# A change to a kernel

A Trainium2 kernel in raw Bass. Each change is traced through the code before it is run; then its result is given, and at the end why.

## The inputs

From the reference program:

~~~python
kernel_name = 'mk_decoder_preln_d2_seqx_r8_962f89'
~~~

The reference program's inputs, by name, type and shape:

~~~text
x: float32 [16, 64, 128]
ctx_1024: float32 [16, 64, 128]
mask_Bx1x1xS2_fk0: float32 [16, 1, 1, 64]
L0_attn_Wq: float32 [128, 128]
L0_attn_Wk: float32 [32, 128]
L0_attn_Wv: float32 [32, 128]
L0_attn_Wp: float32 [128, 128]
L0_attn_q_gain: float32 [16]
L0_xattn_Wq: float32 [128, 128]
L0_xattn_bq: float32 [128]
L0_xattn_Wk: float32 [128, 128]
L0_xattn_bk: float32 [128]
L0_xattn_Wv: float32 [128, 128]
L0_xattn_bv: float32 [128]
L0_xattn_Wo: float32 [128, 128]
L0_xattn_bo: float32 [128]
L0_ffn_gate_w: float32 [128, 8]
L0_ffn_w1: float32 [8, 128, 512]
L0_ffn_w2: float32 [8, 512, 128]
L0_ffn_w3: float32 [8, 128, 512]
L1_attn_Wqk_w: float32 [256, 128]
L1_attn_Wqk_b: float32 [256]
L1_attn_Wv_w: float32 [128, 128]
L1_attn_Wv_b: float32 [128]
L1_attn_Wn_w: float32 [16, 128]
L1_attn_Wn_b: float32 [16]
L1_attn_Wo_w: float32 [128, 128]
L1_attn_Wo_b: float32 [128]
L1_ffn_w1: float32 [128, 512]
L1_ffn_b1: float32 [512]
L1_ffn_w2: float32 [512, 128]
L1_ffn_b2: float32 [128]
~~~

## The kernel

This version passes the check below. Parts that the changes do not touch are left out, as marked.

~~~python
from contextlib import ExitStack
import numpy as np
import concourse.bass as bass
from concourse import mybir
F32 = mybir.dt.float32
BF16 = mybir.dt.bfloat16
I32 = mybir.dt.int32
ALU = mybir.AluOpType
ACT = mybir.ActivationFunctionType
X = mybir.AxisListType.X
P = 128
D = 128
BATCH, SEQ = 16, 64
NT = BATCH * SEQ // P
NQ = NT // 2
H, HD, NG, NR = 16, 8, 4, 4
# ... lines 17 to 19 left out
MAGIC = 1.5 * 2.0 ** 23
LN_EPS = 1e-5
RMS_EPS = float(np.finfo(np.float32).eps)
AUG = HD + 1
OW = H * AUG
# ... lines 25 to 27 left out
DEEP = 3
# ... lines 29 to 40 left out
JOBS = [(j[0], int(j[1])) for j in (
# ... lines 42 to 58 left out
OUT_BANK = {"A": "AC", "B": "AC", "D": "Op"}
def stages():
    st = {}
    def add(name, i, engine, cost, after, bank=None, emptied_by=()):
        st[name, i] = (engine, cost, [a for a in after if a and a[1] >= 0], bank, emptied_by)
    where = {j: n for n, j in enumerate(JOBS)}
    a_jobs, d_jobs = ([n for n, (L, _) in enumerate(JOBS) if L == k] for k in "AD")
    for n, (L, t) in enumerate(JOBS):
        def before(name, n=n):
            return name, n - DEEP
        A, masked = L == "A", L != "D"
        k = a_jobs.index(n) if A else 0
        x_from = {"A": None, "B": ("update", where["A", t]), "D": ("comb", t)}[L]
# ... lines 72 to 74 left out
        add("front", n, "vector", 1.68 if A else 0.38, [("rstd", n), before("xT"), k >= 4 and ("rotB", a_jobs[k - 4])])
        add("xT", n, "tensor", 0.1, [("front", n), before("proj"), before("projv")], "Mp", [("xTin", n)])
        add("xTin", n, "scalar", 0.32, [("xT", n), before("proj"), before("projv")])
        filled = n > 0 and ("turn" if JOBS[n - 1][0] == "A" else "proj", n - 1)
        if A:
            add("proj", n, "tensor", 0.1, [("xTin", n), k >= 4 and ("values", a_jobs[k - 4])], "Mp", [("qkvout", n)])
            add("qkvout", n, "scalar", 0.72, [("proj", n), k >= 2 and ("rotB", a_jobs[k - 2])])
            add("rotA", n, "vector", 0.57, [("qkvout", n)])
# ... lines 83 to 85 left out
        else:
            add("bias", n, "pool", 0.45, [("front", n), ("params", 0)])
            add("proj", n, "tensor", 0.45 if L == "B" else 0.9, [("xTin", n), filled], "Qp", [("take", n)])
        if L == "D":
            add("projv", n, "tensor", 0.22, [("proj", n), before("values")], "Mp", [("add", n)])
            add("add", n, "vector", 0.34, [("projv", n)])
            add("nexp", n, "scalar", 0.3, [("add", n), d_jobs.index(n) >= 4 and ("norm", d_jobs[d_jobs.index(n) - 4])])
        add("take", n, "scalar", {"A": 1.45, "B": 0.66, "D": 3.46}[L],
            [("turn" if A else "proj", n), before("scores"), before("again")])
        add("scores", n, "tensor", {"A": 1.34, "B": 0.8, "D": 1.05}[L],
            [("take", n), L == "B" and ("tkin", 2 * (t // 4)), L == "B" and ("tkin", 2 * (t // 4) + 1)], "Sp", [("shift", n)])
        add("shift", n, "vector", 1.33 if masked else 1.25, [("scores", n), before("values"), before("maxT")])
        if masked:
            add("maxT", n, "tensor", 0.22, [("shift", n)], "Mp", [("qadd", n)])
# ... lines 100 to 113 stand in the diff
        add("tk", i, "tensor", 1.6, [("textin", i // 2 * 2), ("textin", i // 2 * 2 + 1), ("params", 0)], f"FU{i % 2}", [("tkin", i)])
        add("tkin", i, "scalar", 2.84, [("tk", i)])
        add("tv", i, "tensor", 0.45, [("textin", i), ("params", 0)], "Mp", [("tvin", i)])
        add("tvin", i, "vector", 0.45, [("tv", i)])
    add("params", 0, "vector", 0.2, [("front", where["A", 1])])
    add("tnorm", 0, "pool", 1.75, [("tsum", 0)])
    add("tnorm2", 0, "vector", 0.45, [("tnorm", 0)])
    for i in range(NQ):
        add("text", i, "tensor", 0.25, [], "Mp", [("textin", i)])
        add("textin", i, "scalar", 0.42, [("text", i)])
        add("tn", i, "vector", 0.5, [("tnorm2", 0), ("tnT", i - 1)])
        add("tnT", i, "tensor", 0.22, [("tn", i)], "Mp", [("tnin", i)])
        add("tnin", i, "scalar", 0.42, [("tnT", i)])
    for q in range(NQ):
        add("pstats", q, "vector", 1.0, [("update", where["B", 2 * q + i]) for i in range(2)])
        add("prstd", q, "pool", 0.74, [("pstats", q)])
        add("pnorm", q, "vector", 0.65, [("prstd", q)])
        add("pT", q, "tensor", 0.22, [("pnorm", q)], "Qp", [("pTin", q)])
        add("pTin", q, "scalar", 0.42, [("pT", q), ("logits", q - 2)])
# ... lines 133 to 147 left out
    for u in range(UNITS):
        g = UNIT[u][0]
        add("W", u, "sp", 0.8, [("table", g), ("down", u - WB)])
        add("X", u, "sp", 0.8, [("table", g)] + [("scat", i) for i in range(2 * NT) if GROUP[i // 2] == g] + [("xgT", u - WB)])
        add("xgT", u, "tensor", 0.1, [("X", u)], "Mp", [("xgTin", u)])
# ... lines 153 to 188 left out
    for name, i in sorted(st):
# ... lines 190 to 192 left out
    for s in st:
        st[s][2][:] = [a for a in st[s][2] if a in st]
    return st, turn_of
def plan():
    st, turn_of = stages()
    followers, path = {}, {}
    for s, (_, _, after, _, _) in st.items():
        for a in after:
            followers.setdefault(a, []).append(s)
    missing = {s: len(followers.get(s, ())) for s in st}
    stack = [s for s in st if not missing[s]]
    while stack:
        s = stack.pop()
        path[s] = st[s][1] + LATENCY[st[s][0]] + LANDING.get(s[0], 0.0) + max((path[f] for f in followers.get(s, ())), default=0.0)
        for a in st[s][2]:
# ... lines 208 to 210 left out
    urgency = {s: path[s] + URGENCY.get(s[0], 0) for s in st}
# ... lines 212 to 214 left out
    missing = {s: len(st[s][2]) for s in st}
    for s in st:
        if not missing[s]:
            ready[st[s][0]].append(s)
    free_at = {"vector": 12.0, "scalar": 6.0, "tensor": 13.0, "pool": 9.0, "sp": 9.0}
    full, empties = {}, {}
    waiting = set(turn_of.values()) | set(turn_of)
    for s, (_, _, _, bank, emptied_by) in st.items():
# ... lines 223 to 229 stand in the diff
        for event in sorted(e for e in events if e[0] == now):
            events.remove(event)
            s = event[2]
            if not s:
                continue
            for filler in empties.get(s, ()):
                for bank in banks(filler):
                    full[bank] -= 1
            for f in followers.get(s, ()):
                missing[f] -= 1
                if not missing[f]:
                    ready[st[f][0]].append(f)
        for e in engines:
            can = [s for s in ready[e] if not any(full.get(k) for k in banks(s)) and turn_of.get(s) not in waiting] if free_at[e] <= now else []
            if can:
# ... lines 245 to 248 left out
                if st[s][3]:
                    for bank in banks(s):
                        full[bank] = len(st[s][4])
                free_at[e] = now + st[s][1]
                events += [(free_at[e], 1, ()), (free_at[e] + LATENCY[e] + LANDING.get(s[0], 0.0), 0, s)]
    assert sum(s in st for o in order.values() for s in o) == len(st)
    return order
def build(nc, d, out):
    ctx = ExitStack()
    with ctx:
        def sb(name, shape, dt=F32):
            return ctx.enter_context(nc.sbuf_tensor(name, shape, dt))
        def sem(name):
            return ctx.enter_context(nc.semaphore(name))
# ... lines 263 to 276 left out
        ident, emask = const(P), const(4)
# ... lines 278 to 284 left out
        params = sb("params", [P, d["params"].shape[1]])
        param = carve(params)
        w_out, b_out = {}, {}
        w_q, w_k, w_v, b_q, b_k, b_v = {}, {}, {}, {}, {}, {}
        for L, n in (("B", D), ("D", D + H)):
# ... lines 290 to 303 left out
        alphas = sb("alphas", [P, 4])
        inv_alphas = sb("inv_alphas", [P, 4])
        alpha20 = sb("alpha20", [P, 20])
        cgain, sgain = sb("cgain", [P, 20, HD]), sb("sgain", [P, 20, HD])
# ... lines 308 to 311 left out
        textv = sb("textv", [P, NT, H, AUG])
# ... lines 313 to 319 left out
        small = sb("small", [P, 4])
# ... lines 321 to 323 left out
        xnT = sb("xnT", [P, DEEP, P])
        xintT = sb("xintT", [P, DEEP, P], BF16)
        qkv = sb("qkv", [P, 2, 160])
        vn = sb("vn", [P, DEEP, D + H])
        sq = sb("sq", [P, 2, 20, HD])
# ... lines 329 to 331 left out
        qn, m1, m2 = (sb(n, [P, 20, HD]) for n in ("qn", "m1", "m2"))
        gav = sb("gav", [P, 4, 1])
        qkpad = sb("qkpad", [P, 2, 24, 16])
        mpad = sb("mpad", [P, 2, H, 16])
        vtok = sb("vtok", [P, 4, NG, AUG])
        qT = sb("qT", [P, DEEP, 2, P])
        keys = sb("keys", [P, DEEP, 2, 4, P])
        pT = sb("pT", [P, DEEP, H, 64])
        rden = sb("rden", [P, H])
# ... lines 341 to 347 stand in the diff
        xall = sb("xall", [P, NT, D])
        xallT = sb("xallT", [P, 2, 2, P])
        xg = sb("xg", [P, WB, D])
        xgT = sb("xgT", [P, 2, P])
        th = sb("th", [P, NB, 256])
# ... lines 353 to 372 left out
        mult = by_group("mult", lambda n, _: [P, 2, n], shared=False)
# ... lines 374 to 388 left out
        ha, hi_, hn, g0, g1, hd = (shared[:, 1024 * i:1024 * i + 1024].rearrange("p (k n) -> p k n", k=2) for i in range(6))
        fo = sb("fo", [P, 2 * D])
        hq = sb("hq", [P, FC, 256])
        b1x = sb("b1x", [P, FC])
        quarter = sb("quarter", [P, 1])
# ... lines 394 to 402 stand in the diff
        scattered = [sem(f"scattered{g}") for g in range(NGRP)]
        gathered = [sem(f"gathered{t}") for t in range(NT)]
        stored = sem("stored")
        before_ready, cleared = sem("before_ready"), sem("cleared")
        presets, step, pool_step = sem("presets_done"), sem("dve_step"), sem("pool_step")
        wabs_ready, alpha_mm, tern_ready = sem("wabs_ready"), sem("alpha_mm"), sem("tern_ready")
        tsum_ready, tnorm_ready, tn_ready = sem("tsum_ready"), sem("tnorm_ready"), sem("tn_ready")
        mask_loaded, tk_mm, tk_in, tv_mm, tv_in = (sem(n) for n in ("mask_loaded", "tk_mm", "tk_in", "tv_mm", "tv_in"))
# ... lines 411 to 417 stand in the diff
        Z = {n: sem("Z_" + n) for n in "b1_ready var_ready rstd_ready xn_ready xT_mm xT_in h_mm h_in node_ready f_ready gelu_ready mixed hq_ready out_mm fin".split()}
        kind = [L for L, _ in JOBS]
        tile = [t for _, t in JOBS]
        order = plan()
        def nth(n, kinds):
            return sum(k in kinds for k in kind[:n])
# ... lines 424 to 426 left out
        block = ctx.enter_context(nc.Block())
        @block.sync
        def _(sp):
            sp.dma_start(params_a[:, :], d["params_a"]).then_inc(dma_param_a, 16)
            sp.dma_start(text[:, :, :], d["ctx"].rearrange("(t p) n -> p t n", p=P)).then_inc(dma_text, 16)
            sp.dma_start(params[:, :], d["params"]).then_inc(dma_param, 16)
            sp.dma_start(mask_row[:, :], d["mask"]).then_inc(mask_loaded, 16)
            sp.wait_ge(presets, PRESETS)
            for g in range(NGRP):
                sp.dma_start(d["xg"][g].rearrange("(p c r) n -> p c (r n)", p=P, c=2 * max(SIZE)),
                             zeros[:, :].unsqueeze(1).to_broadcast([P, 2 * max(SIZE), 512])).then_inc(cleared, 16)
# ... lines 438 to 465 left out
        def _(pool):
# ... lines 467 to 474 left out
            nc.gpsimd.memset(qkpad[:, :, 16:24, AUG:AUG + 1], -1.0).then_inc(presets, 1)
# ... lines 476 to 487 left out
            def add_out_bias(n):
# ... lines 489 to 491 left out
                nc.gpsimd.tensor_tensor(x[:, t, :], x[:, t, :], b_out[kind[n]], ALU.add).then_inc(S["biased"], 1)
# ... lines 493 to 518 left out
            def rms_power(n):
                i = nth(n, "A")
                pool.wait_ge(S["rms_ready"], i + 1)
                power(rms[:, i % 2, 1, :], rms[:, i % 2, 0, :], minus_half).then_inc(S["rms_in"], 1)
# ... lines 523 to 543 left out
        def _(pe):
            mm, tr = nc.tensor.matmul, nc.tensor.transpose
            reader = {}
            def fill(bank, *readers):
                for r in reader.get(bank, ()):
                    pe.wait_ge(*r)
                reader[bank] = readers
# ... lines 551 to 554 left out
            mm(Mp[:, 0:4], ones[:, :], wabs[:, :], start=True, stop=True).then_inc(alpha_mm, 1)
# ... lines 556 to 576 left out
            def turn_rows(u):
                pe.wait_ge(xg_loaded[u % WB], 16 * (u // WB + 1))
                fill("Mp", (C["xgT_in"], u + 1))
                tr(Mp[:, 0:P], xg[:, u % WB, :], ident).then_inc(C["xgT_mm"], 1)
            def rank(g):
                fill("Mp", (C["rank_took"], g + 1))
# ... lines 583 to 585 left out
                mm(Mp[:, 0:n], before_b[:, :], hot_b[g][:, :], start=True, stop=False, skip_group_check=True)
                for s_ in range(1, SIZE[g]):
                    mm(Mp[:, s_ * E:n], ones_b[:, :], hot_b[g][:, 0:n - s_ * E], start=False, stop=s_ == SIZE[g] - 1,
                       skip_group_check=True)
                for t in range(SIZE[g]):
                    ins = mm(Mp[:, n:n + E], ones_b[:, :], hot_b[g][:, t * E:t * E + E], start=t == 0, stop=t == SIZE[g] - 1,
                             skip_group_check=True)
                ins.then_inc(C["rank_mm"], 1)
            def turn_x(n):
                fill("Mp", (S["xT_in"], n + 1))
                pe.wait_ge(S["xn_ready"], n + 1)
                if kind[n] == "A":
                    ins = tr(Mp[:, 0:P], xint[:, n % DEEP, :], ident)
                else:
                    ins = tr(Mp[:, 0:P], xn[:, n % DEEP, :], ident)
                ins.then_inc(S["xT_mm"], 1)
            def project(n):
                L, b = kind[n], n % DEEP
                pe.wait_ge(S["xT_in"], n + 1)
                if L == "A":
                    if n == 0:
                        pe.wait_ge(tern_ready, 3)
                    fill("Mp", (S["qkv_in"], nth(n, "A") + 1))
                    mm(Mp[:, 0:192], xintT[:, b, :], tern[:, 0:192], start=True, stop=True).then_inc(S["proj_mm"], 1)
                    return
                fill("Qp", (S["took"], n + 1))
                pe.wait_ge(dma_param, 16)
                for c in range(2):
                    ins = mm(Qp[:, c * P:c * P + P], w_q[L][:, c * P:c * P + P], xnT[:, b, :], start=True, stop=True)
                if L == "D":
                    for c in range(2):
                        ins = mm(Qp[:, 256 + c * P:256 + c * P + P], w_k[L][:, c * P:c * P + P], xnT[:, b, :],
                                 start=True, stop=True)
                ins.then_inc(S["proj_mm"], 1)
# ... lines 620 to 626 stand in the diff
                pe.wait_ge(text_in, 2 * half + 2)
                pe.wait_ge(dma_param, 16)
                pe.wait_ge(mask_loaded, 16)
                mm(FU[:, c, :], w_k["B"][:, c * P:c * P + P],
                   textT[:, 4 * half:4 * half + 4, :].rearrange("p t n -> p (t n)"), start=True, stop=False)
                mm(FU[:, c, :], mask_row[0:1, 0:P], mask_row[0:1, P + 512 * half:P + 512 * half + 512], start=False, stop=True)\
                    .then_inc(tk_mm, 1)
            def text_values(i):
                fill("Mp", (tv_in, i + 1))
                pe.wait_ge(text_in, i + 1)
                pe.wait_ge(dma_param, 16)
                for j in range(2):
                    ins = mm(Mp[:, j * P:j * P + P], textT[:, 2 * i + j, :], w_v["B"], start=True, stop=True)
                ins.then_inc(tv_mm, 1)
            def turn(n):
                b = n % DEEP
                fill("Qp", (S["took"], n + 1))
                pe.wait_ge(S["rotated"], nth(n, "A") + 1)
                for c in range(3):
                    ins = tr(Qp[:, c * P:c * P + P], qkpad[:, nth(n, "A") % 2, 8 * c:8 * c + 8, :].rearrange("p s c -> p (s c)"), ident)
                ins.then_inc(S["turn_mm"], 1)
            def key(n, c):
                if kind[n] == "B":
                    return keyT[:, c, :, tile[n] * P:tile[n] * P + P]
                return keys[:, n % DEEP, 0 if kind[n] == "A" else c, :, :]
            def by_query(n, first):
                b = n % DEEP
                for c in range(2):
                    for a in range(2):
                        o = slice(64 * a, 64 * a + 64)
                        for r in range(2):
                            rows = slice(64 * r, 64 * r + 64)
                            ins = mm(Sp2[o, r, 256 * c:256 * c + 256], qT[rows, b, c, o], key(n, c)[rows, :, o],
                                     start=first, stop=True, skip_group_check=not first)
                return ins
            def by_key(n, bank, first):
                b = n % DEEP
                for c in range(2):
                    for e in range(4):
                        for a in range(2):
                            o = slice(64 * a, 64 * a + 64)
                            for r in range(2):
                                rows = slice(64 * r, 64 * r + 64)
                                at = 64 * (4 * c + e)
                                ins = mm(bank[o, r, at:at + 64], key(n, c)[rows, e, o], qT[rows, b, c, o],
                                         start=first, stop=True, skip_group_check=not first)
                return ins
            def masked_out(bank, table):
                for c in range(2):
                    mm(bank[:, c, :], identb[:, :], table[:, :].unsqueeze(1).to_broadcast([P, 8, 64]), start=True, stop=False,
                       skip_group_check=True)
            Sp2 = Sp[:, :].rearrange("p (c n) -> p c n", c=2)
            def scores(n):
                L = kind[n]
                fill("Sp", (S["shifted"], n + 1))
# ... lines 682 to 684 left out
                if L == "B":
# ... lines 686 to 688 left out
            def turn_max(n):
                i = nth(n, "AB")
                fill("Mp", (S["q_shifted"], i + 1))
                pe.wait_ge(S["shifted"], n + 1)
                for c in range(2):
                    ins = tr(Mp[:, c * P:c * P + P], mpad[:, i % 2, 8 * c:8 * c + 8, :].rearrange("p s c -> p (s c)"), ident)
                ins.then_inc(S["maxT_mm"], 1)
            def scores_again(n):
                i = nth(n, "AB")
                for c in range(2):
                    fill(f"FU{c}", (S["exps_ready"], i + 1))
                if kind[n] == "A":
                    masked_out(FU, causalT_b)
                pe.wait_ge(S["q_shifted"], i + 1)
                by_key(n, FU, kind[n] != "A").then_inc(S["again_mm"], 1)
# ... lines 704 to 709 stand in the diff
                else:
                    pe.wait_ge(S["exps_ready"], nth(n, "AB") + 1)
                if L == "A":
                    pe.wait_ge(S["qkv_in"], nth(n, "A") + 1)
# ... lines 714 to 727 stand in the diff
                fill(name, (S["yT_in"], n + 1))
                if kind[n] == "A":
                    pe.wait_ge(S["quantised"], nth(n, "A") + 1)
                    ins = tr(bank[:, 0:P], yint[:, b, :], ident)
                else:
                    pe.wait_ge(S["normed"], n + 1)
                    ins = tr(bank[:, 0:P], y[:, b, :, :].rearrange("p h c -> p (h c)"), ident)
                ins.then_inc(S["yT_mm"], 1)
            def project_out(n):
                b = n % DEEP
                bank, name = out_bank(n)
                fill(name, (S["x_updated"], n + 1))
                pe.wait_ge(S["yT_in"], n + 1)
                if kind[n] == "A":
                    ins = mm(bank[:, 0:D], yintT[:, b, :], tern[:, 192:320], start=True, stop=True)
                else:
                    ins = mm(bank[:, 0:D], yT[:, b, :], w_out[kind[n]], start=True, stop=True)
                ins.then_inc(S["out_mm"], 1)
            def turn_two(bank, name, src, signal, *readers):
                fill(name, *readers)
                for i in range(2):
                    ins = tr(bank[:, i * P:i * P + P], src[:, i, :], ident)
# ... lines 750 to 759 left out
            def logits(q):
                fill("Mp", (C["lg_in"], q + 1))
                pe.wait_ge(C["xT_in"], q + 1)
                for i in range(2):
                    ins = mm(Mp[:, E * i:E * i + E], xallT[:, q % 2, i, :], gate_w, start=True, stop=True)
# ... lines 765 to 768 left out
            def similarity(p):
                fill("Mp", (G["pick_ready"], p + 1))
                pe.wait_ge(G["xT_in"], p + 1)
                pe.wait_ge(tn_in, NQ)
                for i in range(2):
                    for half in range(2):
                        c = slice(64 * half, 64 * half + 64)
                        ins = mm(Mp[c, 64 * i:64 * i + 64], xzT[:, i, c], tnormT[:, 2 * p + i, c], start=True, stop=True)
# ... lines 777 to 780 left out
            def get_rows(p):
                fill("Op", (G["x_updated"], p + 1))
                pe.wait_ge(G["pickT_in"], p + 1)
                for i in range(2):
                    ins = mm(Op[:, P * i:P * i + P], pickT[:, i, :], text[:, 2 * p + i, :], start=True, stop=True)
# ... lines 786 to 789 left out
            def hidden(k):
                def piece(p):
                    bank, name = ((Qp, "Qp"), (Mp, "Mp"))[k]
                    fill(name, (Z["h_in"], 2 * p + k + 1))
                    pe.wait_ge(Z["xT_in"], p + 1)
                    for i in range(2):
                        c = 2 * k + i
                        ins = mm(bank[:, 256 * i:256 * i + 256], f_w1[:, c * P:c * P + P],
# ... lines 798 to 800 left out
            def last_out(p):
                fill("Mp", (Z["fin"], p + 1))
                pe.wait_ge(Z["hq_ready"], 2 * p + 2)
                for i in range(2):
                    for c in range(FC):
                        ins = mm(Mp[:, P * i:P * i + P], hq[:, c, P * i:P * i + P], f_w2[:, c, :],
# ... lines 807 to 813 stand in the diff
            for stage, i in order["tensor"]:
                pieces[stage](i)
        @block.scalar
        def _(act):
            act.dma_start(x[:, :, :], d["x"].rearrange("(t p) n -> p t n", p=P)).then_inc(dma_x, 16)
            act.dma_start(consts[:, :], d["consts"]).then_inc(dma_const, 16)
            def copy(o, i):
                return nc.scalar.activation(o, i, ACT.Copy)
            def copy_two(o, bank):
                return copy(o.rearrange("p t n -> p (t n)"), bank[:, 0:256])
            def unit_out(u):
# ... lines 825 to 827 left out
                nc.scalar.activation(th[:, u % NB, :], FU[:, u % 2, 0:256], ACT.Tanh, scale=0.5)
                copy(uu[:, u % NB, :], FU[:, u % 2, 256:512]).then_inc(C["u_in"], 1)
            def x_turned(n):
                b = n % DEEP
                act.wait_ge(S["xT_mm"], n + 1)
                if n >= DEEP:
                    act.wait_ge(S["proj_mm"], n - DEEP + 1)
                    act.wait_ge(S["projv_mm"], nth(n - DEEP + 1, "D"))
                if kind[n] == "A":
                    nc.scalar.activation(xintT[:, b, :], Mp[:, 0:P], ACT.Copy, bias=-MAGIC).then_inc(S["xT_in"], 1)
                else:
                    copy(xnT[:, b, :], Mp[:, 0:P]).then_inc(S["xT_in"], 1)
            def qkv_out(n):
                i = nth(n, "A")
                act.wait_ge(S["proj_mm"], n + 1)
                if i >= 2:
                    act.wait_ge(S["rotated"], i - 1)
                if i >= 4:
                    act.wait_ge(S["pv_mm"], [m for m in range(n) if kind[m] == "A"][i - 4] + 1)
                nc.scalar.activation(sq[:, i % 2, :, :].rearrange("p s c -> p (s c)"), Mp[:, 0:160], ACT.Square)
                copy(qkv[:, i % 2, :], Mp[:, 0:160])
                nc.scalar.activation(vtok[:, i % 4, :, 0:HD], Mp[:, 160:192].rearrange("p (g c) -> p g c", c=HD), ACT.Copy,
                                     scale=gav[:, i % 4, :]).then_inc(S["qkv_in"], 1)
            def decay(n):
                i = nth(n, "D")
                act.wait_ge(S["added"], i + 1)
                if i >= 4:
                    act.wait_ge(S["normed"], [m for m in range(n) if kind[m] == "D"][i - 4] + 1)
                nc.scalar.activation(nexp[:, i % 4, :], vn[:, n % DEEP, D:D + H], ACT.Exp, scale=-1.0).then_inc(S["n_in"], 1)
            def take(n):
                L, b = kind[n], n % DEEP
                if L == "A":
                    act.wait_ge(S["turn_mm"], nth(n, "A") + 1)
                else:
                    act.wait_ge(S["proj_mm"], n + 1)
                if n >= DEEP:
                    act.wait_ge(S["scores_mm"], n - DEEP + 1)
                    act.wait_ge(S["again_mm"], nth(n - DEEP + 1, "AB"))
                if L == "A":
                    copy(qT[:, b, :, :].rearrange("p c n -> p (c n)"), Qp[:, 0:256])
                    for e in range(4):
                        ins = nc.scalar.activation(keys[:, b, 0, e, :], Qp[:, 256:384], ACT.Copy, scale=emask[:, e:e + 1])
                    ins.then_inc(S["took"], 1)
                    return
                for c in range(2):
                    ins = nc.scalar.activation(qT[:, b, c, :], Qp[:, c * P:c * P + P], ACT.Identity, bias=b_q[L][:, c:c + 1])
                if L == "D":
                    for c in range(2):
                        for e in range(4):
                            ins = nc.scalar.activation(keys[:, b, c, e, :], Qp[:, 256 + c * P:256 + c * P + P], ACT.Identity,
                                                       bias=b_k[L][:, c, e:e + 1], scale=emask[:, e:e + 1])
                ins.then_inc(S["took"], 1)
            def text_keys_in(i):
                half, c = divmod(i, 2)
                act.wait_ge(tk_mm, i + 1)
                for e in range(4):
                    ins = nc.scalar.activation(keyT[:, c, e, 512 * half:512 * half + 512], FU[:, c, :], ACT.Identity,
                                               bias=b_k["B"][:, c, e:e + 1], scale=emask[:, e:e + 1])
                ins.then_inc(tk_in, 1)
            def exps(n):
                i = nth(n, "AB")
                act.wait_ge(S["again_mm"], i + 1)
                if n >= DEEP:
                    act.wait_ge(S["pv_mm"], n - DEEP + 1)
                nc.scalar.activation(pT[:, n % DEEP, :, :].rearrange("p h q -> p (h q)"), FU[:, :, :].rearrange("p c n -> p (c n)"),
                                     ACT.Exp, scale=SCALE).then_inc(S["exps_ready"], 1)
            def y_turned(n):
                b = n % DEEP
# ... lines 896 to 905 stand in the diff
            def tnorm_turned(i):
                act.wait_ge(tn_mm, i + 1)
                copy_two(tnormT[:, 2 * i:2 * i + 2, :], Mp).then_inc(tn_in, 1)
            def quarter_turned(q):
                act.wait_ge(C["xT_mm"], q + 1)
# ... lines 911 to 917 left out
            def rows_turned(u):
# ... lines 919 to 921 left out
                copy(xgT[:, u % 2, :], Mp[:, 0:P]).then_inc(C["xgT_in"], 1)
            def save_rows(u):
# ... lines 924 to 926 left out
                copy(ys[:, u % WB, :], AC[:, 0:P]).then_inc(C["y_saved"], 1)
# ... lines 928 to 961 left out
            pieces = dict(xTin=x_turned, qkvout=qkv_out, take=take, exps=exps, nexp=decay, tkin=text_keys_in,
                          yTin=y_turned,
# ... lines 964 to 969 left out
        def _(dve):
            v = nc.vector
            count = [0]
            def link(ins):
                count[0] += 1
                ins.then_inc(step, 1)
                dve.wait_ge(step, count[0])
# ... lines 977 to 987 left out
            def quantise(src, g, inv, o):
                link(v.tensor_reduce(small[:, 0:1], src, X, ALU.max, apply_absolute_value=True))
                link(v.tensor_scalar(g, small[:, 0:1], 1e-8, 1.0 / 127.0, ALU.max, ALU.mult))
                link(v.reciprocal(inv, g))
                return v.tensor_scalar(o, src, inv, MAGIC, ALU.mult, ALU.add)
# ... lines 993 to 997 left out
            v.tensor_reduce(wabs[:, 3:4], w_p, X, ALU.add, apply_absolute_value=True).then_inc(wabs_ready, 1)
            def job_stats(n):
                L, t = kind[n], tile[n]
                if L == "B":
                    dve.wait_ge(S["x_updated"], job("A", t) + 1)
                if L == "D":
                    dve.wait_ge(C["x_updated"], t + 1)
# ... lines 1005 to 1014 left out
            v.tensor_copy(identb[:, :], ident).then_inc(tern_ready, 1)
# ... lines 1016 to 1031 left out
            for i, (a, b) in enumerate(parts + ((192, 320),)):
                src = w_qkv[:, a:b] if i < 3 else w_p
# ... lines 1034 to 1036 left out
            v.tensor_scalar(tern[:, :], tq[:, :], MAGIC, None, ALU.subtract).then_inc(tern_ready, 1)
# ... lines 1038 to 1052 left out
            def rotate_a(n):
                i = nth(n, "A")
                b = i % 2
                dve.wait_ge(S["qkv_in"], i + 1)
                if i:
                    dve.wait_ge(S["rms_ready"], i)
                if i >= 2:
                    dve.wait_ge(S["rms_in"], i - 1)
                link(v.tensor_reduce(rr[:, :], sq[:, b, :, :], X, ALU.add))
                v.scalar_tensor_tensor(rms[:, b, 0, :], rr[:, :], 1.0 / HD, e_of[:, i % 4, :], ALU.mult, ALU.add)\
                    .then_inc(S["rms_ready"], 1)
            def rotate_b(n):
                i = nth(n, "A")
                b = i % 2
                dve.wait_ge(S["rms_in"], i + 1)
                if i:
                    dve.wait_ge(S["rotated"], i)
# ... lines 1070 to 1078 left out
                v.tensor_tensor(qkpad[:, b, 16:24, 0:HD].rearrange("p (u g) c -> p u g c", u=2),
                                m1[:, 16:20, :].unsqueeze(1).to_broadcast([P, 2, NG, HD]),
                                m2[:, 16:20, :].unsqueeze(1).to_broadcast([P, 2, NG, HD]), ALU.add).then_inc(S["rotated"], 1)
            def add_bias(n):
                dve.wait_ge(S["projv_mm"], nth(n, "D") + 1)
                if n >= DEEP:
                    dve.wait_ge(S["pv_mm"], n - DEEP + 1)
                    if kind[n - DEEP] == "D":
                        dve.wait_ge(S["n_in"], nth(n - DEEP + 1, "D"))
                v.tensor_tensor(vn[:, n % DEEP, :], Mp[:, 0:D + H], b_v["D"], ALU.add).then_inc(S["added"], 1)
            def text_values_in(i):
                dve.wait_ge(tv_mm, i + 1)
                v.tensor_tensor(textv[:, 2 * i:2 * i + 2, :, 0:HD], Mp[:, 0:256].rearrange("p (t h c) -> p t h c", t=2, c=HD),
                                b_v["B"].rearrange("p (h c) -> p h c", c=HD).unsqueeze(1).to_broadcast([P, 2, H, HD]), ALU.add)\
                    .then_inc(tv_in, 1)
            def shift(n):
                dve.wait_ge(S["scores_mm"], n + 1)
                sc = Sp[:, :].rearrange("p (h k) -> p h k", h=H)
                if kind[n] == "D":
                    if n >= DEEP:
                        dve.wait_ge(S["pv_mm"], n - DEEP + 1)
                    v.tensor_tensor(pT[:, n % DEEP, :, :], sc, causalT.unsqueeze(1).to_broadcast([P, H, 64]), ALU.mult)\
                        .then_inc(S["shifted"], 1)
                    return
                i = nth(n, "AB")
                if i >= 2:
                    dve.wait_ge(S["maxT_mm"], i - 1)
                for r in range(2):
                    at = mpad[:, i % 2, :, AUG].rearrange("p (c r e) -> p c r e", c=2, r=2)
                    ins = v.tensor_reduce(at[:, :, r, :], sc[:, 8 * r:8 * r + 8, :].rearrange("p (c e) k -> p c e k", c=2), X, ALU.max)
                ins.then_inc(S["shifted"], 1)
            def shift_queries(n):
                i = nth(n, "AB")
                dve.wait_ge(S["maxT_mm"], i + 1)
                dve.wait_ge(S["took"], n + 1)
                q = qT[:, n % DEEP, :, :].rearrange("p c n -> p (c n)")
                v.tensor_tensor(q, q, Mp[:, 0:256], ALU.add).then_inc(S["q_shifted"], 1)
            def norm(n):
                L, b = kind[n], n % DEEP
# ... lines 1118 to 1147 stand in the diff
                    dve.wait_ge(S["biased"], nth(n, "BD") + 1)
                    v.tensor_tensor(x[:, t, :], x[:, t, :], (AC if OUT_BANK[L] == "AC" else Op)[:, 0:D], ALU.add)\
                        .then_inc(S["x_updated"], 1)
            def two(t0):
                return x[:, t0:t0 + 2, :].rearrange("p t n -> p (t n)")
            def both(g, a):
                return a.unsqueeze(1).to_broadcast([P, 2, SIZE[g], E])
            def top(g, k):
                link(v.tensor_reduce(thr[g][:, k, :], base[g][:, k, :, :], X, ALU.max))
                link(v.tensor_tensor(tied[g][:, :, :], base[g][:, k, :, :], thr[g][:, k, :].unsqueeze(2).to_broadcast([P, SIZE[g], E]),
                                     ALU.is_equal))
                link(v.scalar_tensor_tensor(tied[g][:, :, :], tied[g][:, :, :], -64.0, iota8.unsqueeze(1).to_broadcast([P, SIZE[g], E]),
                                            ALU.mult, ALU.add))
                link(v.tensor_reduce(first[g][:, :], tied[g][:, :, :], X, ALU.min))
                link(v.tensor_tensor(hot[g][:, k, :, :], tied[g][:, :, :], first[g][:, :].unsqueeze(2).to_broadcast([P, SIZE[g], E]),
# ... lines 1163 to 1173 left out
            def slots(g):
                dve.wait_ge(C["rank_mm"], g + 1)
                link(v.tensor_tensor(place[g][:, :, :], Mp[:, 0:SIZE[g] * E].rearrange("p (t e) -> p t e", e=E),
                                     ebase.unsqueeze(1).to_broadcast([P, SIZE[g], E]), ALU.add))
# ... lines 1178 to 1180 left out
                link(v.tensor_reduce(slot_f[g][:, :, :], chosen[g][:, :, :, :], X, ALU.add))
                v.tensor_copy(slot[g][:, :, :], slot_f[g][:, :, :]).then_inc(C["slot_ready"], 1)
            def table(g):
                link(v.tensor_scalar(tiles_of[:, :], tiles_of[:, :], MAGIC, MAGIC, ALU.add, ALU.subtract))
                counts = tiles_of[:, :].unsqueeze(1)
                link(v.tensor_tensor(tri[:, :, :], counts.to_broadcast([P, E, E]), ltri, ALU.mult))
# ... lines 1187 to 1223 left out
            def combine(t):
# ... lines 1225 to 1229 left out
                v.scalar_tensor_tensor(x[:, t, :], yr[:, t, 1, :], mult[g][:, 1, t - FIRST[g]:t - FIRST[g] + 1], x[:, t, :],
                                       ALU.mult, ALU.add).then_inc(C["x_updated"], 1)
# ... lines 1232 to 1252 left out
            def nodes(p, k):
# ... lines 1254 to 1259 left out
                v.tensor_scalar(n_, n_, MAGIC, MAGIC, ALU.add, ALU.subtract).then_inc(Z["node_ready"], 1)
                dve.wait_ge(Z["node_ready"], 2 * p + k + 1)
                v.scalar_tensor_tensor(hi, hi, 1.0 / 64, n_, ALU.mult, ALU.subtract).then_inc(Z["f_ready"], 1)
            def blend(p, k):
                a, b, h = g0[:, k, :], g1[:, k, :], hd[:, k, :]
                if p:
                    dve.wait_ge(Z["out_mm"], p)
# ... lines 1267 to 1278 left out
            def finish(p):
                dve.wait_ge(Z["out_mm"], p + 1)
# ... lines 1281 to 1287 left out
            def text_inverse(_):
# ... lines 1289 to 1291 left out
            def with_params(_):
# ... lines 1293 to 1300 left out
            def experts_stats(q):
                dve.wait_ge(S["x_updated"], max(job("B", 2 * q), job("B", 2 * q + 1)) + 1)
# ... lines 1303 to 1313 left out
            def match_stats(p):
                dve.wait_ge(S["x_updated"], max(job("D", 2 * p), job("D", 2 * p + 1)) + 1)
# ... lines 1316 to 1318 left out
            def match_norm(p):
                tt = slice(2 * p, 2 * p + 2)
# ... lines 1321 to 1323 left out
                link(v.reciprocal(xnorm[:, tt], xnorm[:, tt]))
# ... lines 1325 to 1332 left out
            def add_rows(p):
                dve.wait_ge(G["got_mm"], p + 1)
                v.tensor_tensor(two(2 * p), two(2 * p), Op[:, 0:256], ALU.add).then_inc(G["x_updated"], 1)
                dve.wait_ge(G["x_updated"], p + 1)
                moments([2 * p, 2 * p + 1]).then_inc(Z["var_ready"], 1)
            def last_norm(p):
                dve.wait_ge(Z["rstd_ready"], p + 1)
                dve.wait_ge(G["xT_mm"], p + 1)
                for i in range(2):
                    ins = normalise(xz[:, i, :], 2 * p + i)
# ... lines 1343 to 1349 stand in the diff
                          nodes1=lambda p: nodes(p, 1), blend0=lambda p: blend(p, 0), blend1=lambda p: blend(p, 1),
                          finish=finish)
            for stage, i in order["vector"]:
                pieces[stage](i)
def layout(a):
    f = np.float32
    order = np.array([4 * (h % 4) + h // 4 for h in range(H)])
    place = np.array([8 * r + 4 * c + e for c in range(2) for r in range(2) for e in range(4)])
    def heads(m, axis, order=order):
        shape = m.shape[:axis] + (H, HD) + m.shape[axis + 1:]
        return np.take(m.reshape(shape), order, axis).reshape(m.shape)
    def slots(m, fill=0.0):
        o = np.zeros((m.shape[0], H, 16), f)
        o[:, :, 0:HD] = m.reshape(m.shape[0], H, HD)[:, place]
        return o.reshape(m.shape[0], H * 16)
# ... lines 1365 to 1371 left out
    inv = f(1.0) / np.power(f(10000.0), np.arange(0, HD, 2, dtype=f) / f(HD)).astype(f)
    ang = (at.astype(f)[:, None] * inv[None, :]).astype(f)
    c, s = np.cos(ang).astype(f), np.sin(ang).astype(f)
    rope_c = np.broadcast_to(np.concatenate([c, c], 1)[:, None], (P, 20, HD))
    rope_s = np.broadcast_to(np.concatenate([s, -s], 1)[:, None], (P, 20, HD))
# ... lines 1377 to 1385 left out
    def column(b, ones=None):
        o = slots(b.reshape(1, -1)).reshape(H, 16)
# ... lines 1388 to 1390 left out
    def split(c):
        return np.stack([np.where(emask[:, e:e + 1] > 0, c, f(0)) for e in range(4)], 2)
    params = [slots(a[n + "Wq"]), slots(a[n + "Wk"]), a[n + "Wv"], a[n + "Wo"]]
# ... lines 1394 to 1425 left out
~~~

## The check

Each version is built for the chip and then run in the instruction-level simulator with its race detector on. The run must end, and the outputs must be finite and agree with the reference within bounds. A version can fail by a data race, a semaphore race, a deadlock, NaN or inf, wrong values, a read of memory that it has not written, or a refusal by the build. The simulator fills memory that was never written with NaN and refuses most reads of bytes that still belong to an earlier tile. The race detector takes semaphore waits and drains, with what follows from them, as order. Queue order serves between TensorE's matmuls and transposes, except in the row-tile case below; on another engine it does not order a compute instruction's write after an earlier compute instruction's read, whatever the distance. It also counts as data races, when nothing orders them, two engines on one PSUM bank and 32-partition quadrant, reads included; two matmuls from different row tiles of one tiling mode into one bank and quadrant; and two Pool instructions in which different Q7 cores both read or both write the same 16 partitions, the cores being counted from each operand's start partition. A wait on an engine's compute instruction covers its earlier compute instructions. Most reads of SBUF or PSUM bytes last written under another tensor's name are refused, padding included.

## Change 1, to the kernel above

~~~diff
--- before.py
+++ after.py
@@ -100,14 +100,16 @@
             add("qadd", n, "vector", 0.45, [("maxT", n)])
             add("again", n, "tensor", 1.56 if A else 1.05, [("qadd", n)], "FU", [("exps", n)])
             add("exps", n, "scalar", 1.07, [("again", n), before("values")])
-        add("values", n, "tensor", 1.92, [("exps" if masked else "shift", n), L == "D" and ("add", n), A and ("qkvout", n),
-                                          L == "B" and ("tvin", t // 2), before("yT")], "Op", [("norm", n)])
+        add("values", n, "tensor", 1.1, [("exps" if masked else "shift", n), L == "D" and ("add", n), A and ("qkvout", n),
+                                          L == "B" and ("tvin", t // 2), before("yT")], "OA", [("norm", n)])
         add("norm", n, "vector", 0.33 if L == "D" else 0.62, [("values", n), before("yT"), L == "D" and ("nexp", n)])
         if A:
-            add("yq", n, "vector", 1.06, [("norm", n)])
+            add("ymax", n, "vector", 0.3, [("norm", n)])
+            add("swap", n, "tensor", 0.15, [("ymax", n)], "Mp", [("yq", n)])
+            add("yq", n, "vector", 0.95, [("swap", n)])
         ob = OUT_BANK[L]
         add("yT", n, "tensor", 0.1, [("yq" if A else "norm", n), before("out")], ob, [("yTin", n)])
-        add("yTin", n, "scalar", 0.32, [("yT", n), before("out")])
+        add("yTin", n, "scalar", 0.6, [("yT", n), before("out")])
         add("out", n, "tensor", 0.1 if A else 0.22, [("yTin", n)], ob, [("update", n)])
         add("update", n, "vector", 0.58 if A else 0.33, [("out", n), ("bias", n)])
     for i in range(4):
@@ -223,7 +225,7 @@
         for r in emptied_by:
             empties.setdefault(r, []).append(s)
     def banks(s):
-        return ("FU0", "FU1") if st[s][3] == "FU" else (st[s][3],)
+        return {"FU": ("FU0", "FU1"), "OA": ("Op", "AC")}.get(st[s][3], (st[s][3],))
     events = [(t, 1, ()) for t in free_at.values()]
     while events:
         now = min(e[0] for e in events)
@@ -341,7 +343,8 @@
         nexp = sb("nexp", [P, 4, H])
         y = sb("y", [P, DEEP, H, HD])
         yint = sb("yint", [P, DEEP, D])
-        ygam = sb("ygam", [P, DEEP, 1])
+        ygam = sb("ygam", [P, DEEP, 2])
+        ymax, ybig = sb("ymax", [P, 2]), sb("ybig", [P, 2])
         yT = sb("yT", [P, DEEP, P])
         yintT = sb("yintT", [P, DEEP, P], BF16)
         qt = sb("qt", [P, D])
@@ -394,9 +397,9 @@
         Sp = ctx.enter_context(nc.psum_tensor("Sp", [P, 1024], F32))
         FU = ctx.enter_context(nc.psum_tensor("FU", [P, 2, 512], F32))
         Qp = ctx.enter_context(nc.psum_tensor("Qp", [P, 512], F32))
-        Op = ctx.enter_context(nc.psum_tensor("Op", [P, 512], F32))
+        OA = ctx.enter_context(nc.psum_tensor("OA", [P, 2, 512], F32))
+        Op, AC = OA[:, 0, :], OA[:, 1, :]
         Mp = ctx.enter_context(nc.psum_tensor("Mp", [P, 512], F32))
-        AC = ctx.enter_context(nc.psum_tensor("AC", [P, 512], F32))
         dma_x, dma_text, dma_const, dma_param_a, dma_param = (sem(n) for n in (
             "x_loaded", "text_loaded", "consts_loaded", "params_a_loaded", "params_loaded"))
         w_loaded, xg_loaded, y_stored = ([sem(f"{n}{i}") for i in range(WB)] for n in ("w_loaded", "xg_loaded", "y_stored"))
@@ -411,7 +414,7 @@
         text_mm, text_in, tn_mm, tn_in = sem("text_mm"), sem("text_in"), sem("tn_mm"), sem("tn_in")
         S = {n: sem("S_" + n) for n in (
             "var_ready rstd_ready xn_ready xT_mm xT_in proj_mm projv_mm turn_mm took scores_mm shifted maxT_mm q_shifted again_mm "
-            "exps_ready pv_mm normed quantised yT_mm yT_in out_mm x_updated biased qkv_in rms_ready rms_in rotated added n_in").split()}
+            "exps_ready pv_mm normed quantised yT_mm yT_in out_mm x_updated ymax_ready swap_mm swap_in biased qkv_in rms_ready rms_in rotated added n_in").split()}
         C = {n: sem("C_" + n) for n in "var_ready rstd_ready xn_ready xT_mm xT_in logits_mm lg_in hot_ready rank_mm rank_took slot_ready "
              "tab_ready home_ready z_ready zexp_ready mult_ready xgT_mm xgT_in gu_mm u_in gated h_ready down_mm y_saved x_updated".split()}
         G = {n: sem("G_" + n) for n in "var_ready powers_ready xn_ready xT_mm xT_in sim_mm pick_ready pickT_mm pickT_in got_mm x_updated".split()}
@@ -620,7 +623,11 @@
             def project_values(n):
                 fill("Mp", (S["added"], nth(n, "D") + 1))
                 pe.wait_ge(S["xT_in"], n + 1)
-                mm(Mp[:, 0:D + H], xnT[:, n % DEEP, :], w_v["D"], start=True, stop=True).then_inc(S["projv_mm"], 1)
+                mm(Mp[:, 0:D + 8], xnT[:, n % DEEP, :], w_v["D"][:, 0:D + 8], start=True, stop=True)
+                for a in range(2):
+                    ins = mm(Mp[64 * a:64 * a + 64, D + 8:D + H], xnT[:, n % DEEP, 64 - 64 * a:128 - 64 * a], w_v["D"][:, D + 8:D + H],
+                             start=True, stop=True)
+                ins.then_inc(S["projv_mm"], 1)
             def text_keys(i):
                 half, c = divmod(i, 2)
                 fill(f"FU{c}", (tk_in, i + 1))
@@ -704,6 +711,7 @@
             def values(n):
                 L, b, t = kind[n], n % DEEP, tile[n]
                 fill("Op", (S["normed"], n + 1))
+                fill("AC", (S["normed"], n + 1))
                 if L == "D":
                     pe.wait_ge(S["shifted"], n + 1)
                     pe.wait_ge(S["added"], nth(n, "D") + 1)
@@ -714,14 +722,24 @@
                 if L == "B":
                     pe.wait_ge(tv_in, t // 2 + 1)
                 w = HD if L == "D" else AUG
-                for h in range(H):
-                    for a in range(2):
-                        c = slice(64 * a, 64 * a + 64)
-                        v = {"A": vtok[c, nth(n, "A") % 4, h % NG, :], "B": textv[c, t, h, :], "D": vn[c, b, HD * h:HD * h + HD]}[L]
-                        ins = mm(Op[c, w * h:w * h + w], pT[c, b, h, :], v, start=True, stop=True)
+                for i in range(H // 2):
+                    for r in range(2):
+                        h = 8 * r + i
+                        for a in range(2):
+                            c = slice(64 * a, 64 * a + 64)
+                            o = slice(64 * (a ^ r), 64 * (a ^ r) + 64)
+                            v = {"A": vtok[c, nth(n, "A") % 4, h % NG, :], "B": textv[c, t, h, :], "D": vn[c, b, HD * h:HD * h + HD]}[L]
+                            ins = mm(OA[o, r, w * i:w * i + w], pT[c, b, h, :], v, start=True, stop=True)
                 ins.then_inc(S["pv_mm"], 1)
             def out_bank(n):
                 return (AC, "AC") if OUT_BANK[kind[n]] == "AC" else (Op, "Op")
+            def swap_max(n):
+                i = nth(n, "A")
+                fill("Mp", (S["swap_in"], i + 1))
+                pe.wait_ge(S["ymax_ready"], i + 1)
+                for a in range(2):
+                    ins = mm(Mp[64 * a:64 * a + 64, 0:2], ident[:, 64 - 64 * a:128 - 64 * a], ymax[:, :], start=True, stop=True)
+                ins.then_inc(S["swap_mm"], 1)
             def turn_y(n):
                 b = n % DEEP
                 bank, name = out_bank(n)
@@ -807,7 +825,7 @@
                                  start=(c == 0), stop=(c == FC - 1))
                 ins.then_inc(Z["out_mm"], 1)
             pieces = dict(xT=turn_x, proj=project, turn=turn, scores=scores, maxT=turn_max,
-                          again=scores_again, projv=project_values, tk=text_keys, tv=text_values, values=values, yT=turn_y, out=project_out,
+                          again=scores_again, projv=project_values, tk=text_keys, tv=text_values, values=values, swap=swap_max, yT=turn_y, out=project_out,
                           text=turn_text, tnT=turn_tnorm, pT=turn_quarter, logits=logits, xgT=turn_rows, rank=rank,
                           gu=gate_up, down=down, gT=turn_match, sim=similarity, pickT=turn_pick,
                           got=get_rows, zT=turn_last, zh0=hidden(0), zh1=hidden(1), zout=last_out)
@@ -896,10 +914,12 @@
                 act.wait_ge(S["yT_mm"], n + 1)
                 if n >= DEEP:
                     act.wait_ge(S["out_mm"], n - DEEP + 1)
-                if kind[n] == "A":
-                    nc.scalar.activation(yintT[:, b, :], AC[:, 0:P], ACT.Copy, bias=-MAGIC).then_inc(S["yT_in"], 1)
-                else:
-                    copy(yT[:, b, :], (AC if OUT_BANK[kind[n]] == "AC" else Op)[:, 0:P]).then_inc(S["yT_in"], 1)
+                o, src = (yintT if kind[n] == "A" else yT)[:, b, :], AC if OUT_BANK[kind[n]] == "AC" else Op
+                bias = -MAGIC if kind[n] == "A" else 0.0
+                nc.scalar.activation(o[0:64, :], src[0:64, 0:P], ACT.Copy, bias=bias)
+                nc.scalar.activation(o[64:128, :].rearrange("p (a n) -> p a n", a=2),
+                                     src[64:128, 0:P].rearrange("p (a n) -> p a n", a=2)[:, ::-1, :], ACT.Copy, bias=bias)\
+                    .then_inc(S["yT_in"], 1)
             def text_turned(i):
                 act.wait_ge(text_mm, i + 1)
                 copy_two(textT[:, 2 * i:2 * i + 2, :], Mp).then_inc(text_in, 1)
@@ -1118,30 +1138,47 @@
                 dve.wait_ge(S["pv_mm"], n + 1)
                 if n >= DEEP:
                     dve.wait_ge(S["yT_mm"], n - DEEP + 1)
+                w = HD if L == "D" else AUG
+                o = OA[:, :, 0:8 * w].rearrange("p r (h c) -> p r h c", c=w)
+                out = y[:, b, :, :].rearrange("p (r h) c -> p r h c", r=2)
                 if L == "D":
                     j = nth(n, "D")
                     dve.wait_ge(S["n_in"], j + 1)
-                    v.tensor_tensor(y[:, b, :, :], Op[:, 0:D].rearrange("p (h c) -> p h c", c=HD),
-                                    nexp[:, j % 4, :].unsqueeze(2).to_broadcast([P, H, HD]), ALU.mult).then_inc(S["normed"], 1)
+                    v.tensor_tensor(out, o, nexp[:, j % 4, :].rearrange("p (r h) -> p r h", r=2).unsqueeze(3).to_broadcast([P, 2, 8, HD]),
+                                    ALU.mult).then_inc(S["normed"], 1)
                     return
-                o = Op[:, 0:OW].rearrange("p (h c) -> p h c", c=AUG)
                 if n:
                     dve.wait_ge(S["normed"], n)
-                link(v.reciprocal(rden[:, :], o[:, :, HD]))
-                v.tensor_tensor(y[:, b, :, :], o[:, :, 0:HD], rden[:, :].unsqueeze(2).to_broadcast([P, H, HD]), ALU.mult)\
-                    .then_inc(S["normed"], 1)
-            def quantise_y(n):
+                link(v.reciprocal(rden[:, :].rearrange("p (r h) -> p r h", r=2), o[:, :, :, HD]))
+                v.tensor_tensor(out, o[:, :, :, 0:HD], rden[:, :].rearrange("p (r h) -> p r h", r=2).unsqueeze(3).to_broadcast([P, 2, 8, HD]),
+                                ALU.mult).then_inc(S["normed"], 1)
+            def largest_y(n):
                 i, b = nth(n, "A"), n % DEEP
                 dve.wait_ge(S["normed"], n + 1)
                 if i:
+                    dve.wait_ge(S["swap_mm"], i)
+                v.tensor_reduce(ymax[:, :], y[:, b, :, :].rearrange("p (r h) c -> p r (h c)", r=2), X, ALU.max,
+                                apply_absolute_value=True).then_inc(S["ymax_ready"], 1)
+            def quantise_y(n):
+                i, b = nth(n, "A"), n % DEEP
+                dve.wait_ge(S["swap_mm"], i + 1)
+                dve.wait_ge(S["ymax_ready"], i + 1)
+                if i:
                     dve.wait_ge(S["quantised"], i)
-                quantise(y[:, b, :, :].rearrange("p h c -> p (h c)"), ygam[:, b, :], small[:, 1:2], yint[:, b, :])\
-                    .then_inc(S["quantised"], 1)
+                v.tensor_tensor(ybig[:, :], ymax[:, :], Mp[:, 0:2][:, ::-1], ALU.max).then_inc(S["swap_in"], 1)
+                dve.wait_ge(S["swap_in"], i + 1)
+                link(v.tensor_scalar(ygam[:, b, :], ybig[:, :], 1e-8, 1.0 / 127.0, ALU.max, ALU.mult))
+                link(v.reciprocal(ybig[:, :], ygam[:, b, :]))
+                src = y[:, b, :, :].rearrange("p h c -> p (h c)")
+                for r in range(2):
+                    c = slice(64 * r, 64 * r + 64)
+                    ins = v.tensor_scalar(yint[:, b, c], src[:, c], ybig[:, r:r + 1], MAGIC, ALU.mult, ALU.add)
+                ins.then_inc(S["quantised"], 1)
             def update(n):
                 L, t, b = kind[n], tile[n], n % DEEP
                 dve.wait_ge(S["out_mm"], n + 1)
                 if L == "A":
-                    link(v.tensor_tensor(small[:, 3:4], ygam[:, b, :], alphas[:, 3:4], ALU.mult))
+                    link(v.tensor_tensor(small[:, 3:4], ygam[:, b, 0:1], alphas[:, 3:4], ALU.mult))
                     v.scalar_tensor_tensor(x[:, t, :], AC[:, 0:D], small[:, 3:4], x[:, t, :], ALU.mult, ALU.add)\
                         .then_inc(S["x_updated"], 1)
                 else:
@@ -1343,7 +1380,7 @@
                 ins.then_inc(Z["xn_ready"], 1)
             pieces = dict(stats=job_stats, front=front, rotA=rotate_a, rotB=rotate_b, add=add_bias, shift=shift, qadd=shift_queries,
                           tvin=text_values_in,
-                          norm=norm, update=update, tnorm2=text_inverse, params=with_params,
+                          norm=norm, ymax=largest_y, update=update, tnorm2=text_inverse, params=with_params,
                           tn=text_normalised, pstats=experts_stats, pnorm=experts_norm, lgcopy=logits_out, route=route, slots=slots, table=table, yq=quantise_y,
                           spread=spread, mults=mults, gate=gate, comb=combine, gstats=match_stats, gnorm=match_norm,
                           best=best_row, gadd=add_rows, znorm=last_norm, nodes0=lambda p: nodes(p, 0),
~~~

### Trace

1. Hunks in order.
- Planner: `values` fills "OA"; new A stages `ymax`, `swap` (bank Mp, emptied by `yq`); `banks("OA")` gives Op and AC.
- `ygam` becomes [P, DEEP, 2]; new single buffers `ymax`, `ybig`.
- PSUM: `OA` [P, 2, 512] replaces `Op` and `AC`, now views of it. The bank count stays 2+2+1+2+1 = 8.
- New semaphores `ymax_ready`, `swap_mm`, `swap_in`.
- `project_values`: the last 8 decay columns are written with token halves swapped.
- `values`: fills both banks; bank r, output partitions `a ^ r`. New `swap_max`.
- `y_turned`: two activations, the second reverses the column halves.
- `norm` reads both banks; new `largest_y`; `quantise_y` rewritten; `update` reads `ygam[:, b, 0:1]`.

2. Row tiles in `values`. The operands start at partition 64a, so a is the row tile. For each i the four matmuls are: (r0,a0) row tile 0 to Op partitions 0-63; (r0,a1) row tile 64 to Op 64-127; (r1,a0) row tile 0 to AC 64-127; (r1,a1) row tile 64 to AC 0-63. Do two row tiles meet in one bank and quadrant? Inside `values` each bank half has a single row tile, for i = 0, 3 and 7 alike. Every matmul has `start=True, stop=True` on its own columns, `w * i` to `w * i + w`, at most 72. The Trainium skill, "PSUM — Partial Sum Buffer", states that such a matmul clears bits and not data, so earlier columns survive.

3. Neighbours on TensorE. AC partitions 0-63 now receive row tile 64 in the 64x64 mode. The other printed AC writers (`turn_y`, `project_out`) contract over all 128 rows, a different mode, and `fill("AC", (S["normed"], n + 1))` waits on the previous reader of AC. The next filler waits on `normed` n+1, which follows `pv_mm` n+1. `swap_max` and the split `project_values` contract over 128 rows into Mp, and each goes through `fill("Mp", ...)`, which also separates them from the 64-column `similarity` matmuls.

4. Layout of `y`. Columns 0-63 hold heads 0-7 of token p; columns 64-127 hold heads 8-15 of token p^64. In `norm`, `o[:, :, :, HD]` is the denominator from the same matmul as its values, so `rden` matches per partition. It reads columns 0-71 (A, B) or 0-63 (D) of each bank, all written by `values` under the name OA. For D, `nexp` columns 8-15 must belong to token p^64: the split matmul writes `Mp[64a:64a+64, 136:144]` from `xnT` columns 64-128 (a=0) and 0-64 (a=1), which is the swap. Columns 0-135 come from the first matmul, so `add_bias` reading `Mp[:, 0:144]` finds everything written. The value columns 0-127 of `vn` stay unswapped, as `vn[c, b, ...]` needs. `b_v["D"]` is added per column; its layout is left out.

5. Turning back. After `tr`, rows 0-63 carry features of heads 0-7 with column j = token j; rows 64-127 carry column j = token j^64. The second activation reads `[:, ::-1, :]` over a = 2 blocks of 64, so output column j takes source column j^64, which is token j. The step of -64 elements stays in one partition row. `yT_in` rides on the second activation, and a wait on it covers the first. The writes to `yT`/`yintT` go to disjoint partitions and follow `out_mm` n-2.

6. Scale per token. `ymax[p,0]` is the low-head maximum of token p, `ymax[p,1]` the high-head maximum of token p^64. `swap_max`: out[64a+m] = sum over k of ident[k, 64-64a+m]·ymax[k], so `Mp[p, j] = ymax[p^64, j]`. Reversed: `ybig[p,0] = max(ymax[p,0], ymax[p^64,1])`, the full maximum of token p; `ybig[p,1] = max(ymax[p,1], ymax[p^64,0])`, that of token p^64. Columns 0-63 use `ybig[:, 0:1]`, columns 64-127 use `ybig[:, 1:2]`, both right. `update` has token p on partition p and takes column 0. The operand mix is one SBUF and one PSUM input, which VectorE allows. The product with an identity in fp32 is a selection, the same kind of operand as other fp32 matmuls here.

7. `ybig` across jobs. For i = 0 it is first written by the max. Then `dve.wait_ge(S["swap_in"], 1)`, the linked `tensor_scalar`, the linked `reciprocal` overwriting `ybig`, and two reads. For i = 1 `dve.wait_ge(S["quantised"], 1)` covers both reads before the new write. For i = 7 it is `quantised` 7. The writes to `yint[:, b]` follow `normed` n+1, whose `norm` waited `yT_mm` n-2.

8. `ymax` across jobs. It has one slot and two readers: `swap_max` on TensorE and the max in `quantise_y` on VectorE. `largest_y` for i = 1 waits `swap_mm` 1 (the TensorE read) and `normed` n+1. Is the VectorE read by `quantise_y(0)` ordered before the write of i = 1? No wait on `swap_in` or `quantised` is printed in `largest_y`, and queue order does not order a write after a read on VectorE, so a chain is needed.

9. The chain. `normed` n+1 for the later A job n' comes from `norm(n')`. If `quantise_y(0)` stands before `norm(n')` in the vector queue, the wait on `normed` covers it. More directly, `quantise_y` itself executes `dve.wait_ge(S["swap_in"], i + 1)` right after the read, so every later vector instruction follows the completed read. The question reduces to queue position: can the planner put `ymax` of job n' ahead of `yq` of job n? Then `ymax` would be overwritten before `quantise_y(n)` reads it. That write follows `swap_mm`, and the read follows in queue; values of the wrong job would be paired with `Mp`.

10. Does the plan forbid that order? `ymax(n')` needs `norm(n')`, which needs `values(n')`, which needs both Op and AC empty. Nothing marks AC full between `norm(n)` and `yT(n)`, and `yT(n)` now lies three stages later (`ymax`, `swap`, `yq`). So `values(n')` can start once `norm(n)` has ended, if its exps are ready. Timing: `values` 1.1 plus latency, then `norm` 0.62, against `ymax` 0.3, `swap` 0.15 plus any hold on Mp, and two latencies. With Mp free, `yq(n)` becomes ready about when `norm(n')` does, and a stage ordering by `turn_of` and urgency decides. `swap(n)` can queue behind `values(n')` on TensorE, but then it ends 0.15 later, and `yq(n)` is ready before `norm(n')` finishes, so it competes with `ymax(n')`. The lines that build `turn_of` and choose among `can` are left out. The earlier job's `yq` feeds `update` and the B job, and `ymax(n')` also needs `norm(n')` done first, which favours `yq(n)`.

11. Deadlock. `swap_max` holds Mp until `swap_in`; the planner empties it by `yq`. "OA" sets `full` on both banks and `norm` lowers both. `fill("AC")` for a D job waits on `x_updated`, `yT_in`, `normed` or an expert reader; the planner blocks `values` while AC is full. Between `yT(n)` and `out(n)`, AC is empty after `yTin`, and an inserted `values(n')` waits `yT_in`, after which `project_out` waits `normed` n'+1, issued without need of `out(n)`. Op already worked in this pattern through the same `fill` lines. `S["normed"]` counts all jobs in order, unchanged.

12. Weighing. No fault is certain on the printed lines: banks, layout, scales and counts all close. The riskiest new access is the write of the single `ymax`, closed against TensorE by `dve.wait_ge(S["swap_mm"], i)` and against VectorE by `dve.wait_ge(S["swap_in"], i + 1)` provided the plan keeps `yq(n)` ahead of the next `ymax`; otherwise wrong values would follow. A build refusal of the reversed patterns ranks after that. The version is expected to pass.

Verdict before the run: it passes the check (chance of passing: 66 in 100).

### Result

The version failed with a data race.

~~~text
RaceCondition: Single-core race (core 0)
READ(ymax) without proper synchronization with prior op WRITE(ymax) which is DVE instruction #171, but this READ is only synchronized with DVE instructions through #170.
Prior Instruction I-6421 : DVE TensorReduce wait:S[S_swap_mm]>=3 out=[dt.float32@ymax_set:[[2, 128], [1, 2]]] in=[dt.float32@y_set:[[384, 128], [64, 2], [1, 64]]] op=AluOpType.max axis=AxisListType.X apply_absolute_value=True  update:S[S_ymax_ready]++1
Current Instruction I-6429 : DVE TensorTensor wait:S[S_quantised]>=2 out=[dt.float32@ybig_set:[[2, 128], [1, 2]]] in=[dt.float32@ymax_set:[[2, 128], [1, 2]], dt.float32@Mp_set+1:[[512, 128], [-1, 2]]] op=AluOpType.max  update:S[S_swap_in]++1
~~~

## Trying a fix

Steps 9 and 10 found it. The message's write, waiting `swap_mm` 3, is `largest_y` for i = 3; its read, waiting `quantised` 2, is `quantise_y` for i = 2. The plan must keep each `ymax` behind the previous A job's `yq`.

~~~diff
--- before.py
+++ after.py
@@ -105,5 +105,5 @@
         add("norm", n, "vector", 0.33 if L == "D" else 0.62, [("values", n), before("yT"), L == "D" and ("nexp", n)])
         if A:
-            add("ymax", n, "vector", 0.3, [("norm", n)])
+            add("ymax", n, "vector", 0.3, [("norm", n), k >= 1 and ("yq", a_jobs[k - 1])])
             add("swap", n, "tensor", 0.15, [("ymax", n)], "Mp", [("yq", n)])
             add("yq", n, "vector", 0.95, [("swap", n)])
~~~

Each `ymax` now follows the earlier `yq` in the vector queue, and that `yq` executes its wait on `swap_in` right after reading `ymax`, so the overwrite is ordered. The edge points to an earlier A job and nothing in `norm` or `swap` of that job needs the later `ymax`, so no cycle appears. The main risk is that the reshuffled plan exposes another reuse hazard, likely one resting on left-out lines, or a fault in the new layout that the race hid. Chance of passing: 80 in 100.

The patched version passed the check.

The run confirms that the edge from the previous A job's `yq` to `ymax` removes the race and leaves no other fault that the check finds; the patched version was not run on a chip. It cures the fault and gives up only the freedom to plan a `ymax` ahead of the earlier `yq`. "The plan must keep each `ymax` behind" is too strong: one `ymax` slot per job in flight, in `sb("ymax", [P, 2])` and its uses, is another place to mend.

## Why change 1 failed

The deciding rule comes from the message: a read needs a wait or an explicit drain that covers the last earlier write of its bytes, and queue position on VectorE does not supply it. The Trainium skill, "VectorE: DVE Perf Modes", notes that AWS's compiler treats a same-engine read after a write as needing a semaphore. Before the change, `quantise` wrote and read the maximum inside one stage under `link`, so no other job's write could come between.

A chip would be harmed too (not run). With the later job's maxima beside the earlier job's `Mp`, `ybig[p,0]` and `ybig[p^64,1]` can differ, so heads 8-15 are quantised with one scale and restored with another.

The trace in hindsight. Steps 8 to 10 reached the pair and then discounted it. Step 10 asked "Does the plan forbid that order?", found no printed edge, and still ended with "which favours `yq(n)`". That assumed how the unprinted choice among ready stages falls, for every A job. Its "`yq(n)` is ready before `norm(n')` finishes" held only with Mp free and `swap(n)` issued next. The printed code left the other order open: `add("ymax", n, "vector", 0.3, [("norm", n)])` needs no bank, while `yq` sits behind `swap`, which must wait for Mp, a bank that many stages fill.

Steps 9 and 12 also named only the wrong values, with "otherwise wrong values would follow". A chip can meet those, but the check's finding was missed: "the read follows in queue" gives a position and no order. In that order the read's wait on `ymax_ready` stops one write short, which is a data race and is reported before any values are compared.

To carry over. When a change splits a producer and its readers into separate planned stages around a single-slot buffer, check that the next job's write is held behind every reader, both in the plan and by waits, or that each job in flight has its own slot. If the order rests on the planner's timing alone, treat it as open until the built order has been read.
